# Rebalancing the projection phase: projection job order, three-way bf16 split, squares, row statistics and constant-row DMAs across the engines

A Trainium2 kernel in raw Bass, reviewed for correctness before it was run.

## The reference

~~~python
import numpy as np
import jax
import jax.numpy as jnp
def _softmax(x, axis=-1):
    return jax.nn.softmax(x, axis=axis)
def _gelu(x):
    return jax.nn.gelu(x, approximate=True)
def _silu(x):
    return jax.nn.silu(x)
def _sigmoid(x):
    return jax.nn.sigmoid(x)
def _layernorm(x, axis=-1, eps=1e-05):
    m = jnp.mean(x, axis=axis, keepdims=True)
    v = jnp.var(x, axis=axis, keepdims=True)
    return (x - m) / jnp.sqrt(v + eps)
def _scatter_add(tgt, idx, src, axis=0):
    return tgt.at[idx].add(src)
def _segment_sum(src, seg, n):
    return jax.ops.segment_sum(src, seg, n)
kernel_name = 'mk_xattn_ffn_d1_seqx_r4_236a9b'
def setup_inputs(seed: int=0):
    np.random.seed(seed)
    _w = jnp.asarray
    def _rec_inputs():
        import jax
        import jax.numpy as jnp
        _rk = jax.random.key(seed)
        x = -0.0002928 + 1 * jax.random.normal(jax.random.fold_in(_rk, 1), (2, 1024, 256), jnp.float32)
        _lenS = 1024 - jax.random.randint(jax.random.fold_in(_rk, 7), (2,), 0, max(1, 1024 // 4) + 1, jnp.int32)
        _lenS2 = 154 - jax.random.randint(jax.random.fold_in(_rk, 8), (2,), 0, max(1, 154 // 4) + 1, jnp.int32)
        _ctx_1024P = jax.random.normal(jax.random.fold_in(_rk, 11), (2, 16, 256), jnp.float32)
        _ctx_1024c = jax.random.dirichlet(jax.random.fold_in(_rk, 511), 0.3 * jnp.ones((16,), jnp.float32), (2, 154))
        _ctx_1024t = jnp.einsum('bsk,bkd->bsd', _ctx_1024c, _ctx_1024P)
        _ctx_1024t = _ctx_1024t * jax.lax.rsqrt(jnp.mean(jnp.square(_ctx_1024t)) + 1e-12) * 0.953939
        ctx_1024 = 0.000227908 + 0.99994 * (_ctx_1024t + 0.3 * jax.random.normal(jax.random.fold_in(_rk, 611), (2, 154, 256), jnp.float32))
        return (x, ctx_1024)
    x, ctx_1024 = _rec_inputs()
    def _L0_xattn_setup():
        import jax, jax.numpy as jnp
        import numpy as np
        HEADS = 16
        key = jax.random.key(seed)
        ks = jax.random.split(key, 6)
        b, n, m, dim = (2, 512, 128, 256)
        s = dim ** (-0.5)
        return {'x': jax.random.normal(ks[0], (b, n, dim), jnp.float32), 'mem': jax.random.normal(ks[1], (b, m, dim), jnp.float32), 'Wq': jax.random.normal(ks[2], (dim, dim), jnp.float32) * s, 'Wkv': jax.random.normal(ks[3], (dim, 2 * dim), jnp.float32) * s, 'Wout': jax.random.normal(ks[4], (dim, dim), jnp.float32) * s, 'bout': jnp.zeros((dim,), jnp.float32)}
    _L0_xattn_all = _L0_xattn_setup()
    _L0_xattn_in = {k: v for k, v in _L0_xattn_all.items() if k in ('Wq', 'Wkv', 'Wout', 'bout')}
    del _L0_xattn_all
    def _L0_ffn_setup():
        import jax, jax.numpy as jnp
        import numpy as np
        key = jax.random.key(seed)
        k0, k1, k2, k3 = jax.random.split(key, 4)
        B, S, D, F, E = (8, 512, 256, 512, 8)
        x = jax.random.normal(k0, (B, S, D), dtype=jnp.float32)
        Wg = jax.random.normal(k1, (D, E), dtype=jnp.float32) * 0.02
        W1 = jax.random.normal(k2, (E, D, F), dtype=jnp.float32) * 0.02
        W2 = jax.random.normal(k3, (E, F, D), dtype=jnp.float32) * 0.02
        return {'x': x, 'Wg': Wg, 'W1': W1, 'W2': W2}
    _L0_ffn_all = _L0_ffn_setup()
    _L0_ffn_in = {k: v for k, v in _L0_ffn_all.items() if k in ('Wg', 'W1', 'W2')}
    del _L0_ffn_all
    return {'x': x, 'ctx_1024': ctx_1024, 'L0_xattn_Wq': _L0_xattn_in['Wq'], 'L0_xattn_Wkv': _L0_xattn_in['Wkv'], 'L0_xattn_Wout': _L0_xattn_in['Wout'], 'L0_xattn_bout': _L0_xattn_in['bout'], 'L0_ffn_Wg': _L0_ffn_in['Wg'], 'L0_ffn_W1': _L0_ffn_in['W1'], 'L0_ffn_W2': _L0_ffn_in['W2']}
def reference(x, ctx_1024, L0_xattn_Wq, L0_xattn_Wkv, L0_xattn_Wout, L0_xattn_bout, L0_ffn_Wg, L0_ffn_W1, L0_ffn_W2):
    import jax
    import jax.numpy as jnp
    def _L0_xattn_ref(x, mem, Wq, Wkv, Wout, bout):
        import jax, jax.numpy as jnp
        import numpy as np
        HEADS = 16
        b, n, dim = x.shape
        h = HEADS
        d = dim // h
        scale = d ** (-0.5)
        mem_len = mem.shape[1]
        q = x @ Wq
        xc = jnp.concatenate((mem, x), axis=1)
        kv = xc @ Wkv
        k, v = jnp.split(kv, 2, axis=-1)
        def to_heads(t):
            bb, nn, _ = t.shape
            return t.reshape(bb, nn, h, d).transpose(0, 2, 1, 3)
        q, k, v = (to_heads(q), to_heads(k), to_heads(v))
        dots = jnp.einsum('bhid,bhjd->bhij', q, k) * scale
        j = dots.shape[-1]
        i_idx = jnp.arange(n)[:, None]
        j_idx = jnp.arange(j)[None, :]
        mask = j_idx > i_idx + mem_len
        dots = jnp.where(mask[None, None], -jnp.inf, dots)
        attn = jax.nn.softmax(dots, axis=-1)
        out = jnp.einsum('bhij,bhjd->bhid', attn, v)
        out = out.transpose(0, 2, 1, 3).reshape(b, n, dim)
        return out @ Wout + bout
    def _L0_ffn_ref(x, Wg, W1, W2):
        import jax, jax.numpy as jnp
        import numpy as np
        B, S, D = x.shape
        E = Wg.shape[1]
        T = B * S
        cap = max(1, T // E)
        xt = x.reshape(T, D)
        logits = xt @ Wg
        probs = jax.nn.softmax(logits, axis=-1)
        pT = probs.T
        _, top_idx = jax.lax.top_k(pT, cap)
        sel = jnp.zeros((E, T), dtype=bool).at[jnp.arange(E)[:, None], top_idx].set(True)
        masked = jnp.where(sel, pT, -jnp.inf)
        assigned = sel.any(axis=0)
        tok2exp = jnp.where(assigned, jnp.argmax(masked, axis=0), jnp.argmax(pT, axis=0))
        weights = jnp.take_along_axis(probs, tok2exp[:, None], axis=1)[:, 0]
        out = jnp.zeros_like(xt)
        for e in range(E):
            gate = jnp.where(tok2exp == e, weights, 0.0)
            h = jax.nn.gelu(xt @ W1[e], approximate=False) @ W2[e]
            out = out + gate[:, None] * h
        return out.reshape(B, S, D)
    x = x + _L0_xattn_ref(_layernorm(x, axis=-1), ctx_1024, L0_xattn_Wq, L0_xattn_Wkv, L0_xattn_Wout, L0_xattn_bout)
    x = x + _L0_ffn_ref(_layernorm(x, axis=-1), L0_ffn_Wg, L0_ffn_W1, L0_ffn_W2)
    return x
_drawn_inputs = setup_inputs
def setup_inputs(seed=0):
    import zlib
    import numpy as np
    out = dict(_drawn_inputs(seed))
    spreads = {'L0_xattn_bout': (0.0, 0.1)}
    factors = {'L0_ffn_Wg': 4.095, 'L0_ffn_W1': 3.907, 'L0_ffn_W2': 3.83}
    for name, (base, spread) in spreads.items():
        noise = np.random.default_rng([zlib.crc32(name.encode()), seed]).standard_normal(out[name].shape)
        drawn = base * np.exp(spread * noise) if base else spread * noise
        out[name] = jnp.asarray(drawn.astype(out[name].dtype))
    for name, factor in factors.items():
        out[name] = (out[name] * factor).astype(out[name].dtype)
    return out
~~~

## The kernel before

This version passed the check below.

Parts that the change does not touch are left out, as marked.

~~~python
from contextlib import ExitStack
import concourse.bass as bass
from concourse import mybir
F32 = mybir.dt.float32
BF16 = mybir.dt.bfloat16
I32 = mybir.dt.int32
U32 = mybir.dt.uint32
U16 = mybir.dt.uint16
ALU = mybir.AluOpType
ACT = mybir.ActivationFunctionType
AX = mybir.AxisListType
P = 128
NB = 2
S = 1024
M = 154
D = 256
KT = D // P
H = 16
HD = D // H
NG = 4
GH = H // NG
J = M + S
JT = -(-J // P)
JP = JT * P
QT = S // P
T = NB * S
TT = T // P
E = 8
F = 512
FT = F // P
CAP = T // E
NS = (T + E * (P - 1)) // P + 1
SCALE = float(HD) ** -0.5
EPS = 1e-5
NPROD = 6
QPART = [0, 0, 1, 1, 0, 2]
KPART = [0, 1, 0, 1, 2, 0]
LAG = 7
NPIECES = 10
NREM = 3
XW = 2 * D
RING = 4
NST = 3
NS = -(-NS // RING) * RING
NS_MOST = (T // P + E // 2) // RING * RING
NOWHERE = 1 << 20
KROWS = NPROD * HD
SROWS = KROWS + 2
VC = 32
SAFE = 70.0
NEG = -1.0e30
def first_query(t):
    return max(0, t * P - M)
STEP_TILES = [[0], [5, 6], [4, 7], [3, 8, 9], [1], [2]]
assert sorted(sum(STEP_TILES, [])) == list(range(JT))
STEPS = []
# ... lines 57 to 63 left out
NSTEP = len(STEPS)
# ... lines 65 to 72 left out
NPIECE = sum(len(max_pieces(qt)) for qt in range(QT))
# ... lines 74 to 80 left out
def halves(pieces):
    cut = min(range(1, len(pieces)), key=lambda i: abs(sum(p[2] - p[1] for p in pieces[:i]) - sum(p[2] - p[1] for p in pieces[i:])))
    return pieces[:cut], pieces[cut:]
VALUE_PIECES = [halves(sorted(((t, a, z, c0 - q0) for (t, q0, c0) in step for (a, z) in split_at_bank(q0, S)),
                              key=lambda p: -p[1])) for step in STEPS]
def xattn_ffn(nc, x, ctx, Wq, Wkv, Wout, bout, Wg, W1, W2, out, rows_d, qd, kd, force_shift=False):
    es = ExitStack()
    with es:
        def sb(name, shape, dt=F32):
            return es.enter_context(nc.sbuf_tensor(name, shape, dt))
        def sem(name):
            return es.enter_context(nc.semaphore(name))
        xres = sb("xres", [P, TT, D])
        wts = sb("wts", [P, E * KT * F + E * FT * D])
        w1_sb = wts[:, 0:E * KT * F]
        w2_sb = wts[:, E * KT * F:]
        VN = NB * JT * D
        v_all = wts[:, E * KT * F + E * FT * D - VN:].rearrange("p (b t n) -> p b t n", b=NB, t=JT)
        E_EARLY = (E * FT * D - VN) // (FT * D)
        piece = w1_sb[:, 0:NPIECES * 3 * 512 // 2].bitcast(BF16).rearrange("p (a c n) -> p a c n", a=NPIECES, c=3)
        piece_f = sb("piece_f", [P, 2304])
        sq = piece_f[:, 0:NREM * 256].bitcast(BF16).rearrange("p (a n) -> p a n", a=NREM)
        bsum = piece_f[0:1, NREM * 256:NREM * 256 + KT * P]
        mx = piece_f[:, 0:GH * QT * 3].rearrange("p (h q j) -> p h q j", h=GH, q=QT)
        c0 = GH * QT * 3
        mrow = piece_f[:, c0:c0 + GH * QT].rearrange("p (h q) -> p h q", h=GH)
        c0 += GH * QT
        shift = piece_f[:, c0:c0 + GH * QT].bitcast(BF16).rearrange("p (q h c) -> p q h c", q=QT, h=GH)
        c0 += GH * QT
        shiftT = piece_f[0:2 * GH, c0:c0 + S // 2].bitcast(BF16)
        mid = sb("mid", [P, NB * NG * S])
        xcT = mid[:, 0:NB * KT * JP].rearrange("p (b k n) -> p b k n", b=NB, k=KT)
        oT = mid[:, :].rearrange("p (b g n) -> p b g n", b=NB, g=NG)
        c0 = NB * KT * JP
        bias = mid[:, c0:c0 + D]
        c0 += D
        icol = mid[:, c0:c0 + P].bitcast(I32)
        ic2 = mid[:, c0 + P:c0 + 2 * P].bitcast(I32)
        q_st = [sb(f"q_st{i}", [SROWS, GH, S], BF16) for i in range(2)]
        k_st = [sb(f"k_st{i}", [SROWS, GH, JP], BF16) for i in range(2)]
        v_st = [sb(f"v_st{i}", [P, JT, GH, VC]) for i in range(2)]
        flat_t = sb("pbuf", [P, TT * XW])
# ... lines 123 to 159 left out
        ps = es.enter_context(nc.psum_tensor("ps", [P, 4096], F32))
# ... lines 161 to 240 left out
        fx_ready = sem("fx_ready")
        fx_done = sem("fx_done")
        fh_ready = sem("fh_ready")
        fg_done = sem("fg_done")
        fw_done = sem("fw_done")
        fy_ready = sem("fy_ready")
        fy_done = sem("fy_done")
        def jobs_of(b):
            q = [[("q", b, m, n0, 512) for n0 in range(0, S, 512)] for m in range(KT)]
            k = [[("k", b, m, n0, min(512, J - n0)) for n0 in range(0, J, 512)] for m in range(KT)]
            v = [("v", b, t) for t in range(0, JT, 2)]
            flip = [[("t", b, q4, c) for c in range(KT)] for q4 in range(2)]
            jobs = [("c", b)] + flip[0] + [q[0][0], v[0], k[0][0], v[1]] + flip[1]
            if b == 0:
                return jobs + [q[0][1], k[0][1], k[0][2], q[1][0], v[2], q[1][1], v[3], k[1][0], v[4], k[1][1], k[1][2]]
            return (jobs + [("n", 0), q[0][1], k[0][1], k[0][2], q[1][0], v[2], q[1][1], k[1][0], k[1][1], k[1][2], v[3], v[4]]
                    + [("n", 1)])
        JOBS = jobs_of(0) + jobs_of(1)
        NBK = 8
        def job_bank(jn):
            return bank((jn - len(JOBS)) % NBK)
        def flipped(b, end):
            return b * (1 + 2 * KT) + 1 + (KT * (min(end - M - 1, S - 1) // 512 + 1) if end > M else 0)
        QK = [n for n, j in enumerate(JOBS) if j[0] in "qk"]
        TR = [n for n, j in enumerate(JOBS) if j[0] in "tc"]
        VJ = [n for n, j in enumerate(JOBS) if j[0] == "v"]
        PER_HALF = 5
        PER_B = PER_HALF * KT
        def n2_col(i):
            kind, b, m, n0, w = JOBS[QK[i]]
            return b * PER_B + m * PER_HALF + n0 // 512 + (0 if kind == "q" else S // 512)
        assert sorted(n2_col(i) for i in range(len(QK))) == list(range(len(QK)))
        def stores(slot, n):
            return len([i for i in range(n) if i % NPIECES == slot])
        work_at = [0]
        def work(n):
# ... lines 277 to 291 left out
        TE = TT * E
# ... lines 293 to 335 left out
        LOW = 14
        SHIFTS = [list(range(14, -1, -2)), list(range(LOW - 2, -1, -2))]
        ROUNDS = len(SHIFTS[0]) + len(SHIFTS[1])
# ... lines 339 to 349 left out
        def xt2_bank(t):
            return 0 if t + LAG >= TT + 2 and t % 2 else 6
        blk = es.enter_context(nc.Block())
        @blk.sync
        def _(sp):
            xr = x.rearrange("b (t p) d -> p (b t) d", p=P)
            n = TT // 4
            for i in range(4):
                sp.dma_start(xres[:, i * n:(i + 1) * n, :], xr[:, i * n:(i + 1) * n, :]).then_inc(x_in[i], 16)
                if i == 1:
                    sp.dma_start(wq_sb[:, :, :], Wq.rearrange("(k p) n -> p k n", p=P)).then_inc(w_in, 16)
                    sp.dma_start(wkv_sb[:, :, :], Wkv.rearrange("(k p) n -> p k n", p=P)).then_inc(w_in, 16)
            sp.dma_start(wout_sb[:, :, :], Wout.rearrange("(k p) n -> p k n", p=P)).then_inc(w2_small, 16)
            sp.dma_start(wg_sb[:, :, :], Wg.rearrange("(k p) n -> p k n", p=P)).then_inc(w2_small, 16)
            sp.dma_start(bias[:, :], bout.partition_broadcast(P)).then_inc(bias_in, 16)
            def store_pieces(i0, i1):
                for i in range(i0, i1):
                    kind, b, m, n0, w = JOBS[QK[i]]
                    sp.wait_ge(mid_done, i + 1)
                    sp.wait_ge(low_done, i + 1)
                    dst = (qd if kind == "q" else kd)[b, m, :, :, n0:n0 + w]
                    sp.dma_start(dst.rearrange("c p n -> p c n"), piece[:, i % NPIECES, :, 0:w]).then_inc(qk_out[i % NPIECES], 16)
            def stage(pa, b, m):
                for c in range(NPROD):
                    for st, src, part, w in ((q_st, qd, QPART, S), (k_st, kd, KPART, J)):
                        sp.dma_start(st[pa][c:KROWS:NPROD, :, 0:w],
                                     src[bass.ds(b, 1), bass.ds(m, 1), part[c], GH * HD * pa:GH * HD * (pa + 1), :]
                                     .rearrange("b m (r d) n -> d (b m r) n", d=HD)).then_inc(qk_in[pa], 16)
            def weights(es, which, dst, src, landed, k):
                for e in es:
                    sp.dma_start(dst[:, e * which:(e + 1) * which].rearrange("p (k n) -> p k n", k=k),
                                 src[e].rearrange("(k p) n -> p k n", p=P)).then_inc(landed, 16)
            def first_weights(es):
                weights(es, KT * F, w1_sb, W1, w1_in, KT)
# ... lines 384 to 386 left out
            for i in range(NPIECES):
                sp.wait_ge(qk_out[i], 16 * stores(i, PER_HALF))
            stage(0, 0, 0)
            store_pieces(PER_HALF, PER_B)
            stage(1, 0, 0)
            store_pieces(PER_B, 2 * PER_B)
            for i in range(NPIECES):
                sp.wait_ge(qk_out[i], 16 * stores(i, 2 * PER_B))
            def shift_rows(pa, g0):
                sp.wait_ge(flag_done, g0 // (2 * KT) + 1)
                fl = sp.value_load(flag[0:1, bass.ds(g0 // (2 * KT), 1)], min_val=0, max_val=1)
                with sp.If(fl > 0):
                    sp.wait_ge(shT_ask[pa], g0 // 2 + 1)
                    for r in range(GH):
                        sp.dma_start(q_st[pa][KROWS:SROWS, r, :], shiftT[2 * r:2 * r + 2, :]).then_inc(sh_in[pa], 16)
            sp.wait_ge(lo_done, len(QK))
            shift_rows(0, 0)
            first_weights(range(0, 3))
            for it in range(NG - 1):
                shift_rows(1, it * 2 + 1)
                sp.wait_ge(pv_done, it * (2 * NSTEP) + NSTEP + 2)
                stage(0, (it + 1) // 2, (it + 1) % 2)
                if it < 2:
# ... lines 410 to 412 left out
                shift_rows(0, it * 2 + 2)
                sp.wait_ge(pv_done, it * (2 * NSTEP) + 2 * NSTEP + 2)
                stage(1, (it + 1) // 2, (it + 1) % 2)
            shift_rows(1, 2 * NG - 1)
            sp.wait_ge(v_in, 2 * NG)
            second_weights(range(E_EARLY, E))
            for c in range(TT // 4):
                sp.wait_ge(xn2_done, 4 * c + 4)
                sp.dma_start(rows_d.rearrange("(t p) n -> p t n", p=P)[:, 4 * c:4 * c + 4, :],
                             rows[:, 4 * c:4 * c + 4, :]).then_inc(rows_sent, 16)
            for u in range(RING):
                sp.wait_ge(sent[u], 16 * (NS_MOST // RING))
            sp.wait_ge(texp_done, 2)
            fl = sp.value_load(more[0:1, 0:1], min_val=0, max_val=1)
            with sp.If(fl > 0):
                for u in range(RING):
                    sp.wait_ge(sent[u], 16 * (NS // RING))
        @blk.gpsimd
        def _(pool):
            nc.gpsimd.memset(ones_b[:, :], 1.0).then_inc(ones_made, 1)
            nc.gpsimd.memset(zeros_b[:, :], 0.0).then_inc(ones_made, 1)
            nc.gpsimd.memset(ident[:, :], 0.0).then_inc(ident_made, 1)
            pool.wait_ge(ident_made, 1)
            nc.gpsimd.affine_select(out=ident[:, :], in_=ident[:, :], compare_op=ALU.not_equal, fill=1.0,
                                    base=0, pattern=[[-1, P]], channel_multiplier=1).then_inc(ident_made, 1)
            nc.gpsimd.iota(icol, pattern=[[1, P]], base=0, channel_multiplier=0).then_inc(iota_made, 1)
            nc.gpsimd.iota(irow[:, :], pattern=[[0, 1]], base=0, channel_multiplier=1).then_inc(iota_made, 1)
            nc.gpsimd.iota(jint[:, :], pattern=[[1, 4]], base=0, channel_multiplier=0).then_inc(iota_made, 1)
            nc.gpsimd.iota(tok[:, :], pattern=[[P, TT]], base=1, channel_multiplier=1).then_inc(iota_made, 1)
            nc.gpsimd.iota(slot_no[:, :], pattern=[[P, NS]], base=NOWHERE, channel_multiplier=1).then_inc(iota_made, 1)
            made = 0
            for i in range(2):
                nc.gpsimd.memset(v_st[i][:, :, :, :], 0.0).then_inc(st_made, 1)
                nc.gpsimd.memset(k_st[i][0:KROWS, :, J:JP].bitcast(F32), 0.0).then_inc(st_made, 1)
                made += 2
            pool.wait_ge(st_made, made)
            for i in range(2):
                nc.gpsimd.memset(v_st[i][:, 0:JT - 1, :, HD:HD + 1], 1.0).then_inc(st_made, 1)
                made += 1
            pool.wait_ge(st_made, made)
            for i in range(2):
                nc.gpsimd.memset(v_st[i][0:J - (JT - 1) * P, JT - 1, :, HD:HD + 1], 1.0).then_inc(st_made, 1)
                made += 1
            pool.wait_ge(st_made, made)
            nc.gpsimd.memset(tri[:, :], 0.0).then_inc(tri_made, 1)
            pool.wait_ge(tri_made, 1)
            nc.gpsimd.affine_select(out=tri[:, :], in_=tri[:, :], compare_op=ALU.is_ge, fill=NEG,
                                    base=0, pattern=[[-1, P]], channel_multiplier=1).then_inc(tri_made, 1)
            nc.gpsimd.memset(zero1[:, :], 0).then_inc(tri_made, 1)
            def load_v(pa, b, m):
                g = 2 * m + pa
                nc.gpsimd.tensor_copy(v_st[pa][:, :, :, 0:HD],
                                      v_all[:, bass.ds(b, 1), :, bass.ds(g * (GH * HD), GH * HD)]
                                      .rearrange("p b t (h c) -> p (b t) h c", h=GH)).then_inc(v_in, 1)
            for i in range(len(QK)):
                w = JOBS[QK[i]][4]
                if i == PER_B + 1:
                    pool.wait_ge(vcopy_done, len(VJ) // 2)
                    for pa in range(2):
                        load_v(pa, 0, 0)
                pool.wait_ge(mid_done, i + 1)
                nc.gpsimd.tensor_tensor(piece[:, i % NPIECES, 2, 0:w], rem[:, i % NREM, 0:w],
                                        piece[:, i % NPIECES, 1, 0:w], ALU.subtract).then_inc(low_done, 1)
            pool.wait_ge(bias_in, 16)
            pool.wait_ge(xn_done, TT)
            for t in range(TT):
                nc.gpsimd.tensor_tensor(xres[:, t, :], xres[:, t, :], bias, ALU.add).then_inc(biased, 1)
            pool.wait_ge(vcopy_done, len(VJ))
            with pool.Fori(0, NG - 1) as it:
                for pa in range(2):
                    pool.wait_ge(pv_done, it * (2 * NSTEP) + NSTEP * (pa + 1) + 2)
                    load_v(pa, (it + 1) // 2, (it + 1) % 2)
            pool.wait_ge(idx_done, 2)
            pool.wait_ge(rows_sent, 16 * (TT // 4))
            pool.wait_ge(ot_ready, TT)
            def take(u, k, at):
                nc.gpsimd.tensor_tensor(take_ix[u][:, :], slot_tok[:, bass.ds(k, 1)], zero1[:, :], ALU.add).then_inc(took, 1)
                pool.wait_ge(took, at)
                pool.sem_inc(index_there, 1)
# ... lines 492 to 494 left out
            def give(u, k, at):
                pool.wait_ge(fy_done, k + 1 + 2)
                nc.gpsimd.tensor_tensor(give_ix[u][:, :], slot_tok[:, bass.ds(k, 1)], zero1[:, :], ALU.add).then_inc(took, 1)
                pool.wait_ge(took, at)
                pool.sem_inc(index_there, 1)
# ... lines 500 to 519 left out
            with pool.If(fl > 0):
                with pool.Fori(NS_MOST // RING, NS // RING) as it:
                    for u in range(RING):
                        take(u, it * RING + u, it * (2 * RING) + u + 1)
                    for u in range(RING):
                        pool.wait_ge(sent[u], it * 16)
                        give(u, it * RING + u, it * (2 * RING) + RING + u + 1)
        @blk.scalar
        def _(act):
            def root(c):
                act.wait_ge(ve_done, c + 1)
                nc.scalar.activation(rstd[:, 4 * c:4 * c + 4], ve[:, 4 * c:4 * c + 4], ACT.Sqrt).then_inc(sqrt_done, 1)
            act.dma_start(ctx_sb[:, :, 0, :], ctx[:, 0:P, :].rearrange("b p d -> p b d")).then_inc(ctx_in, 16)
            act.dma_start(ctx_sb[0:M - P, :, 1, :], ctx[:, P:M, :].rearrange("b p d -> p b d")).then_inc(ctx_in, 16)
            act.wait_ge(ones_made, 2)
            for i in range(2):
                act.dma_start(k_st[i][KROWS:SROWS, :, :].rearrange("p h n -> p (h n)").rearrange("p (a n) -> p a n", n=P),
                              ones_b[0:SROWS - KROWS, None, :].broadcast_to([SROWS - KROWS, GH * JP // P, P])).then_inc(ones_rows, 16)
                act.dma_start(q_st[i][KROWS:SROWS, :, :].rearrange("p h n -> p (h n)").rearrange("p (a n) -> p a n", n=P),
                              zeros_b[0:SROWS - KROWS, None, :].broadcast_to([SROWS - KROWS, GH * S // P, P])).then_inc(ones_rows, 16)
            root(0)
            nqk = nt = 0
            part_due = None
            def middle(i):
                w = JOBS[QK[i]][4]
                act.wait_ge(hi_done, i + 1)
                if i >= NREM:
                    act.wait_ge(norm_done, i - NREM + 1)
                nc.scalar.activation(sq[:, i % NREM, 0:w], piece[:, i % NPIECES, 0, 0:w], ACT.Square).then_inc(sq_done, 1)
                act.wait_ge(lo_done, i + 1)
                nc.scalar.copy(piece[:, i % NPIECES, 1, 0:w], rem[:, i % NREM, 0:w]).then_inc(mid_done, 1)
            for jn, job in enumerate(JOBS):
                if job[0] == "n":
                    continue
                act.wait_ge(proj_ready, jn + 1)
                bk, b = job_bank(jn), job[1]
                if job[0] == "t":
                    q4, k = job[2], job[3]
                    nc.scalar.copy(xcT[:, b, k, M + 512 * q4:M + 512 * q4 + 512], bk).then_inc(tr_done, 1)
                    nt += 1
                    if nt == KT:
                        root(1)
                elif job[0] == "c":
                    nc.scalar.copy(xcT[:, b, :, 0:M], bk[:, 0:KT * M].rearrange("p (k n) -> p k n", k=KT)).then_inc(tr_done, 1)
                elif job[0] == "v":
                    nc.scalar.copy(v_all[:, b, job[2]:job[2] + 2, :], bk.rearrange("p (t n) -> p t n", t=2)).then_inc(vcopy_done, 1)
                else:
                    w, sl = job[4], nqk % NPIECES
                    if nqk >= NPIECES:
                        act.wait_ge(qk_out[sl], 16 * (nqk // NPIECES))
                    nc.scalar.copy(piece[:, sl, 0, 0:w], bk[:, 0:w]).then_inc(hi_done, 1)
                if part_due is not None:
                    middle(part_due)
                    part_due = None
                if job[0] in "qk":
                    part_due = nqk
                    nqk += 1
                    if nqk == 3:
                        root(2)
                    if nqk == 6:
                        root(3)
                        nc.scalar.activation(warm[:, :], rstd[0:1, 0:1], ACT.Exp)
            assert part_due is None
            def exps(g0):
                for s in range(NSTEP):
                    c0 = STEPS[s][0][2]
                    c1 = STEPS[s][-1][2] + S - STEPS[s][-1][1]
                    for r in range(GH):
                        act.wait_ge(st_ready, (g0 * NSTEP + s) * GH + r + 1)
                        if r == 0:
                            act.wait_ge(pv_done, g0 * NSTEP + s + 1)
                        nc.scalar.activation(pbuf[:, s % 2, r, c0:c1], st_ps[(s * GH + r) % NST][:, c0:c1], ACT.Exp,
# ... lines 592 to 595 left out
            for t in range(TT + LAG + 1):
                if t >= 1 and t <= TT:
                    act.wait_ge(ont_ready, t)
                    if t >= 3:
                        act.wait_ge(wo_ready, t - 2)
                    nc.scalar.copy(onT_sb[:, (t - 1) % 2, :], bank(2 + (t - 1) % 2)[:, 0:D]).then_inc(ont_done, 1)
                if t >= 2 and (t - 2) % 4 == 3 and t - 2 < TT:
                    c = (t - 2) // 4
                    act.wait_ge(ve2_done, c + 1)
                    nc.scalar.activation(rstd[:, 4 * c:4 * c + 4], ve[:, 4 * c:4 * c + 4], ACT.Sqrt).then_inc(sqrt2_done, 1)
                u = t - LAG
                if 0 <= u < TT:
                    act.wait_ge(xt2_ready, u + 1)
                    if u >= 2:
                        act.wait_ge(lg_ready, u - 1)
                    nc.scalar.copy(xt2_sb[:, u % 2, :], bank(xt2_bank(u))[:, 0:D]).then_inc(xt2_done, 1)
            act.wait_ge(lsub_done, 1)
            nc.scalar.activation(r_probs, r_probs, ACT.Exp).then_inc(lexp_done, 1)
# ... lines 614 to 618 left out
            def ffn_w(pa, k):
                e = act.value_load(r_texp[0:1, bass.ds(k, 1)], min_val=0, max_val=E - 1)
                act.wait_ge(fh_ready, k + 1)
                nc.scalar.copy(w1c_sb[pa], w1_sb[:, bass.ds(e * (KT * F), KT * F)]).then_inc(fw_done, 1)
            def ffn_x(pa, k):
                act.wait_ge(fx_ready, k + 1)
                act.wait_ge(fh_ready, k + 1)
                nc.scalar.copy(xT_sb[pa], bank(pa)[:, 0:D]).then_inc(fx_done, 1)
            def ffn_h(pa, k):
                act.wait_ge(fh_ready, k + 1 + 2)
                act.wait_ge(fy_ready, k + 1)
                nc.scalar.activation(hT_sb[pa], bank(2 + pa), ACT.Gelu).then_inc(fg_done, 1)
            def tiles(k, last):
                for u in range(RING):
                    nxt = u < RING - 1 or not last
# ... lines 634 to 650 left out
        def _(pe):
# ... lines 652 to 655 left out
            def free_bank(jn):
# ... lines 657 to 660 left out
                elif jn in QK:
                    pe.wait_ge(lo_done, QK.index(jn) + 1)
                else:
                    pe.wait_ge(flag_done, JOBS[jn][1] + 1)
            for jn, job in enumerate(JOBS):
# ... lines 666 to 668 left out
                if job[0] == "t":
                    q4, k = job[2], job[3]
                    for i in range(4):
                        pe.wait_ge(xn_done, b * QT + 4 * q4 + i + 1)
                        last = nc.tensor.transpose(bk[:, i * P:(i + 1) * P],
                                                   xn[:, b * QT + 4 * q4 + i, k * P:(k + 1) * P], ident[:, :])
# ... lines 675 to 709 left out
            pe.wait_ge(low_done, len(QK))
            pe.wait_ge(ones_rows, 16 * 4)
            def scores(pa, s, r, g0):
                pe.wait_ge(exp_done, (g0 * NSTEP + s) * GH + r + 1)
# ... lines 714 to 717 left out
                last.then_inc(st_ready, 1)
            def values(pa, s, g0, half):
                pieces = VALUE_PIECES[s][half]
                if s == 0:
# ... lines 722 to 735 left out
            def maxima(pa, g0):
# ... lines 737 to 756 left out
                pe.wait_ge(sh_in[pa], g0 // 2 * (16 * GH) + 16 * GH)
            def values_before(half, pa, s, g0, before_g):
                if s > 0:
                    values(pa, s - 1, g0, half)
# ... lines 761 to 845 left out
            nc.tensor.matmul(bank(1)[:, 0:TE], before[:, :], r_hotb, start=True, stop=True)
            nc.tensor.matmul(bank(2)[:, 0:TE], ones_b[:, :], r_hotb, start=True, stop=True).then_inc(rank_ready, 1)
            keep_running(80)
            for t in range(TT):
# ... lines 850 to 880 left out
            def first(k, nth):
                ffn_xt(0, k, nth)
                ffn_w1(0, k)
                ffn_xt(1, k + 1, nth)
            def tiles(k, nth, last):
                for u in range(RING):
                    if u + 1 < RING or not last:
# ... lines 888 to 901 left out
        def _(v):
# ... lines 903 to 907 left out
            v.sem_inc(o_free, 1)
            v.sem_inc(fy_done, 2)
            for pa in range(2):
                v.sem_inc(mx_done[pa], 2)
            nc.vector.memset(xcT[:, :, :, J:JP], 0.0).then_inc(pad_done, 1)
            def statistics(t, src):
                seq(nc.vector.bn_stats(stats[:, t, :], src))
                nc.vector.bn_aggr(mv[:, t, :], stats[:, t, :]).then_inc(dve_step, 1)
                steps[0] += 1
            def variances(c, done):
                v.wait_ge(dve_step, steps[0])
                nc.vector.tensor_scalar_add(ve[:, 4 * c:4 * c + 4], mv[:, 4 * c:4 * c + 4, 1], EPS).then_inc(done, 1)
            def normalise(c, rooted, src, dst, done):
                a, w = rstd[:, 4 * c:4 * c + 4], nt1[:, 4 * c:4 * c + 4]
                v.wait_ge(rooted, c + 1)
                seq(nc.vector.reciprocal(a, a))
                seq(nc.vector.tensor_tensor(w, a, a, ALU.mult))
                seq(nc.vector.tensor_tensor(w, w, ve[:, 4 * c:4 * c + 4], ALU.mult))
                seq(nc.vector.tensor_scalar(w, w, -0.5, 1.5, ALU.mult, ALU.add))
                seq(nc.vector.tensor_tensor(a, a, w, ALU.mult))
                for t in range(4 * c, 4 * c + 4):
                    nc.vector.tensor_scalar(dst(t), src(t), mv[:, t, 0:1], rstd[:, t:t + 1],
                                            ALU.subtract, ALU.mult).then_inc(done, 1)
            def stats_in(c):
                v.wait_ge(x_in[c], 16)
                for t in range(4 * c, 4 * c + 4):
                    nc.vector.bn_stats(stats[:, t, :], xres[:, t, :]).then_inc(dve_step, 1)
                    steps[0] += 1
                v.wait_ge(dve_step, steps[0])
                for t in range(4 * c, 4 * c + 4):
                    nc.vector.bn_aggr(mv[:, t, :], stats[:, t, :]).then_inc(dve_step, 1)
                    steps[0] += 1
                variances(c, ve_done)
            def rows_in(c):
                normalise(c, sqrt_done, lambda t: xres[:, t, :], lambda t: xn[:, t, :], xn_done)
            stats_in(0)
            rows_in(0)
            stats_in(1)
            rows_in(1)
            def indices(op, val):
                if op is None:
                    seq(nc.vector.tensor_copy(fcol[:, :], icol))
                    seq(nc.vector.tensor_copy(frow[:, 0:1], irow[:, :]))
                else:
                    seq(nc.vector.tensor_scalar(ic2, icol, val, None, op))
                    seq(nc.vector.tensor_scalar(ir2[:, :], irow[:, :], val, None, op))
                    seq(nc.vector.tensor_copy(fcol[:, :], ic2))
                    seq(nc.vector.tensor_copy(frow[:, 0:1], ir2[:, :]))
            def head_constants():
                v.wait_ge(iota_made, 5)
                v.wait_ge(ident_made, 2)
# ... lines 959 to 961 left out
                v.wait_ge(heads_made, 1)
            def expert_constants():
                indices(ALU.bitwise_and, E - 1)
                seq(nc.vector.tensor_scalar(same_e[:, :], fcol[:, :], frow[:, 0:1], None, ALU.is_equal))
                indices(ALU.logical_shift_right, 3)
                seq(nc.vector.tensor_scalar(prev_e[:, :], fcol[:, :], frow[:, 0:1], None, ALU.is_gt))
                seq(nc.vector.tensor_tensor(prev_e[:, :], prev_e[:, :], same_e[:, :], ALU.mult))
            def order_constants():
                indices(None, 0)
                seq(nc.vector.tensor_scalar(before[:, :], fcol[:, :], frow[:, 0:1], None, ALU.is_gt))
                seq(nc.vector.tensor_scalar(seen[:, :], fcol[:, :], frow[:, 0:1], None, ALU.is_ge))
            def digit_constants():
                for i, sh in enumerate(SHIFTS[0] + SHIFTS[1]):
                    nc.vector.tensor_scalar(digit[:, i, :], jint[:, :], float(1 << sh), None, ALU.mult).then_inc(dve_step, 1)
                    steps[0] += 1
                v.wait_ge(dve_step, steps[0])
            def bound(b):
                v.wait_ge(norm_done, PER_B * (b + 1))
                for m in range(KT):
                    o = b * PER_B + m * PER_HALF
                    for c, (a, z) in enumerate([(o, o + 2), (o + 2, o + PER_HALF)]):
                        nc.vector.reduce_max(bpeak[:, b, m, c:c + 1], n2[:, a:z], AX.X).then_inc(bound_done, 1)
            def set_flag(b):
                jn = JOBS.index(("n", b))
                v.wait_ge(proj_ready, jn + 1)
                limit = (SAFE / SCALE) ** 2 if not force_shift else -1.0
                seq(nc.vector.tensor_copy(bsum, job_bank(jn)[0:1, 0:KT * P]))
                seq(nc.vector.tensor_tensor(bsum, bsum, job_bank(jn)[0:1, KT * P:2 * KT * P], ALU.mult))
                seq(nc.vector.reduce_max(bnd[0:1, 0:1], bsum, AX.X))
                nc.vector.tensor_scalar(flag[0:1, b:b + 1], bnd[0:1, 0:1], limit, None, ALU.is_gt).then_inc(flag_done, 1)
            DURING = {1: [lambda: stats_in(2)], 2: [lambda: rows_in(2)], 4: [lambda: stats_in(3)], 5: [lambda: rows_in(3)],
                      7: [head_constants], PER_B - 1: [lambda: bound(0)], PER_B + 2: [lambda: set_flag(0)],
                      PER_B + 3: [expert_constants], PER_B + 5: [order_constants], PER_B + 6: [digit_constants]}
            for i in range(len(QK)):
                kind, b, m, n0, w = JOBS[QK[i]]
                v.wait_ge(hi_done, i + 1)
                if i >= NREM:
                    v.wait_ge(low_done, i - NREM + 1)
                nc.vector.tensor_tensor(rem[:, i % NREM, 0:w], job_bank(QK[i])[:, 0:w],
                                        piece[:, i % NPIECES, 0, 0:w], ALU.subtract).then_inc(lo_done, 1)
                v.wait_ge(sq_done, i + 1)
                nc.vector.reduce_max(n2[:, n2_col(i):n2_col(i) + 1], sq[:, i % NREM, 0:w], AX.X).then_inc(norm_done, 1)
                for extra in DURING.get(i, []):
                    extra()
            bound(1)
            set_flag(1)
            def take_maxima(pa, g0):
                i = 0
                for r in range(GH):
                    for qt in range(QT):
                        for j, (c0, w) in enumerate(max_pieces(qt)):
                            v.wait_ge(mx_ready[pa], (g0 // 2) * (GH * NPIECE) + i + 1)
                            nc.vector.reduce_max(mx[:, r, qt, j:j + 1], st_ps[0][:, 512 * (i % 2):512 * (i % 2) + w],
                                                 AX.X).then_inc(mx_done[pa], 1)
                            i += 1
                v.wait_ge(mx_done[pa], (g0 // 2) * (GH * NPIECE) + GH * NPIECE + 2)
                hi = shift[:, :, :, 0].rearrange("p q h -> p h q")
                nc.vector.tensor_reduce(mrow, mx, AX.X, ALU.max, negate=True).then_inc(sh_done[pa], 1)
                v.wait_ge(sh_done[pa], g0 // 2 * 3 + 1)
                nc.vector.tensor_copy(hi, mrow[:, :, :]).then_inc(sh_done[pa], 1)
# ... lines 1022 to 1059 left out
            def normalise_heads(t):
# ... lines 1061 to 1065 left out
                nc.vector.tensor_tensor(on_sb[:, t % 2, :].rearrange("p (h c) -> p h c", c=HD), src[:, :, 0:HD],
                                        rec[:, t % 2, :, None].broadcast_to([P, H, HD]), ALU.mult).then_inc(on_done, 1)
            for t in range(TT + 2):
                if t < TT:
                    normalise_heads(t)
                u = t - 2
                if u >= 0:
                    v.wait_ge(wo_ready, u + 1)
                    nc.vector.tensor_tensor(rows[:, u, D:2 * D], xres[:, u, :], bank(4 + u % 2)[:, 0:D], ALU.add).then_inc(x1_done, 1)
                    v.wait_ge(x1_done, u + 1)
                    statistics(u, rows[:, u, D:2 * D])
# ... lines 1077 to 1093 left out
            seq(nc.vector.reduce_max(r_max, lg, AX.X))
            nc.vector.tensor_tensor(pr, lg, r_max[:, :, None].broadcast_to([P, TT, E]), ALU.subtract).then_inc(lsub_done, 1)
            v.wait_ge(lexp_done, 1)
            seq(nc.vector.reduce_sum(r_max, pr, AX.X))
            seq(nc.vector.reciprocal(r_max, r_max))
            nc.vector.tensor_tensor(pr, pr, r_max[:, :, None].broadcast_to([P, TT, E]), ALU.mult).then_inc(probs_done, 1)
            v.wait_ge(pt_ready, 1)
            seq(nc.vector.tensor_copy(r_PT, bank(0)[:, 0:P]))
# ... lines 1102 to 1215 left out
_INS = ["x", "ctx_1024", "L0_xattn_Wq", "L0_xattn_Wkv", "L0_xattn_Wout", "L0_xattn_bout",
        "L0_ffn_Wg", "L0_ffn_W1", "L0_ffn_W2"]
_OUTS = [((NB, S, D), "float32")]
_SCRATCH = [("token_rows", (T, XW), F32),
            ("q_cut", (NB, KT, 3, P, S), BF16),
            ("k_cut", (NB, KT, 3, P, J), BF16)]
def kernel(**inputs):
# ... lines 1223 to 1227 left out
    for name in _INS:
        a = _np.ascontiguousarray(inputs[name])
        arrays[f"in_{name}"] = a
        args.append(nc.dram_tensor(f"in_{name}", a.shape, mybir.dt.from_np(a.dtype), kind="ExternalInput").ap())
    for i, (shape, dtype) in enumerate(_OUTS):
        args.append(nc.dram_tensor(f"out_{i}", shape, mybir.dt.from_np(_np.dtype(dtype)), kind="ExternalOutput").ap())
    for name, shape, dtype in _SCRATCH:
        args.append(nc.dram_tensor(name, shape, dtype, kind="Internal").ap())
# ... lines 1236 to 1239 left out
~~~

## The change

The change takes work off the scalar engine while the query, key and value projections run. GpSimd now rounds the middle bf16 part of each piece from `rem`, so the scalar engine only copies the high part and squares it, and six square slots let it run ahead of the vector engine. The four DMAs that set the constant rows of `q_st` and `k_st` move to the sync queue, and a dummy `Sqrt` brings in the activation table early. Batch 1's value jobs move later, and the remaining row statistics and normalisation are cut into smaller steps between vector pieces.

~~~diff
--- before.py
+++ after.py
@@ -37,8 +37,9 @@
 KPART = [0, 1, 0, 1, 2, 0]
 LAG = 7
 NPIECES = 10
 NREM = 3
+NSQ = 6
 XW = 2 * D
 RING = 4
 NST = 3
 NS = -(-NS // RING) * RING
@@ -98,10 +99,10 @@
         v_all = wts[:, E * KT * F + E * FT * D - VN:].rearrange("p (b t n) -> p b t n", b=NB, t=JT)
         E_EARLY = (E * FT * D - VN) // (FT * D)
         piece = w1_sb[:, 0:NPIECES * 3 * 512 // 2].bitcast(BF16).rearrange("p (a c n) -> p a c n", a=NPIECES, c=3)
         piece_f = sb("piece_f", [P, 2304])
-        sq = piece_f[:, 0:NREM * 256].bitcast(BF16).rearrange("p (a n) -> p a n", a=NREM)
-        bsum = piece_f[0:1, NREM * 256:NREM * 256 + KT * P]
+        sq = piece_f[:, 0:NSQ * 256].bitcast(BF16).rearrange("p (a n) -> p a n", a=NSQ)
+        bsum = piece_f[0:1, NSQ * 256:NSQ * 256 + KT * P]
         mx = piece_f[:, 0:GH * QT * 3].rearrange("p (h q j) -> p h q j", h=GH, q=QT)
         c0 = GH * QT * 3
         mrow = piece_f[:, c0:c0 + GH * QT].rearrange("p (h q) -> p h q", h=GH)
         c0 += GH * QT
@@ -249,13 +250,14 @@
             q = [[("q", b, m, n0, 512) for n0 in range(0, S, 512)] for m in range(KT)]
             k = [[("k", b, m, n0, min(512, J - n0)) for n0 in range(0, J, 512)] for m in range(KT)]
             v = [("v", b, t) for t in range(0, JT, 2)]
             flip = [[("t", b, q4, c) for c in range(KT)] for q4 in range(2)]
-            jobs = [("c", b)] + flip[0] + [q[0][0], v[0], k[0][0], v[1]] + flip[1]
             if b == 0:
-                return jobs + [q[0][1], k[0][1], k[0][2], q[1][0], v[2], q[1][1], v[3], k[1][0], v[4], k[1][1], k[1][2]]
-            return (jobs + [("n", 0), q[0][1], k[0][1], k[0][2], q[1][0], v[2], q[1][1], k[1][0], k[1][1], k[1][2], v[3], v[4]]
-                    + [("n", 1)])
+                return ([("c", b)] + flip[0] + [q[0][0], v[0], k[0][0], v[1]] + flip[1]
+                        + [q[0][1], k[0][1], k[0][2], q[1][0], v[2], q[1][1], v[3], k[1][0], v[4], k[1][1], k[1][2]])
+            return ([("c", b)] + flip[0] + [q[0][0], k[0][0]] + flip[1]
+                    + [("n", 0), q[0][1], v[0], k[0][1], k[0][2], q[1][0], q[1][1], k[1][0], k[1][1], v[1], k[1][2], v[2], v[3], v[4],
+                       ("n", 1)])
         JOBS = jobs_of(0) + jobs_of(1)
         NBK = 8
         def job_bank(jn):
             return bank((jn - len(JOBS)) % NBK)
@@ -361,8 +363,14 @@
                     sp.dma_start(wkv_sb[:, :, :], Wkv.rearrange("(k p) n -> p k n", p=P)).then_inc(w_in, 16)
             sp.dma_start(wout_sb[:, :, :], Wout.rearrange("(k p) n -> p k n", p=P)).then_inc(w2_small, 16)
             sp.dma_start(wg_sb[:, :, :], Wg.rearrange("(k p) n -> p k n", p=P)).then_inc(w2_small, 16)
             sp.dma_start(bias[:, :], bout.partition_broadcast(P)).then_inc(bias_in, 16)
+            sp.wait_ge(ones_made, 2)
+            for i in range(2):
+                sp.dma_start(k_st[i][KROWS:SROWS, :, :].rearrange("p h n -> p (h n)").rearrange("p (a n) -> p a n", n=P),
+                             ones_b[0:SROWS - KROWS, None, :].broadcast_to([SROWS - KROWS, GH * JP // P, P])).then_inc(ones_rows, 16)
+                sp.dma_start(q_st[i][KROWS:SROWS, :, :].rearrange("p h n -> p (h n)").rearrange("p (a n) -> p a n", n=P),
+                             zeros_b[0:SROWS - KROWS, None, :].broadcast_to([SROWS - KROWS, GH * S // P, P])).then_inc(ones_rows, 16)
             def store_pieces(i0, i1):
                 for i in range(i0, i1):
                     kind, b, m, n0, w = JOBS[QK[i]]
                     sp.wait_ge(mid_done, i + 1)
@@ -469,8 +477,10 @@
                 if i == PER_B + 1:
                     pool.wait_ge(vcopy_done, len(VJ) // 2)
                     for pa in range(2):
                         load_v(pa, 0, 0)
+                pool.wait_ge(lo_done, i + 1)
+                nc.gpsimd.tensor_copy(piece[:, i % NPIECES, 1, 0:w], rem[:, i % NREM, 0:w]).then_inc(mid_done, 1)
                 pool.wait_ge(mid_done, i + 1)
                 nc.gpsimd.tensor_tensor(piece[:, i % NPIECES, 2, 0:w], rem[:, i % NREM, 0:w],
                                         piece[:, i % NPIECES, 1, 0:w], ALU.subtract).then_inc(low_done, 1)
             pool.wait_ge(bias_in, 16)
@@ -528,27 +538,21 @@
         def _(act):
             def root(c):
                 act.wait_ge(ve_done, c + 1)
                 nc.scalar.activation(rstd[:, 4 * c:4 * c + 4], ve[:, 4 * c:4 * c + 4], ACT.Sqrt).then_inc(sqrt_done, 1)
+            act.wait_ge(ones_made, 1)
+            nc.scalar.activation(warm[:, :], ones_b[0:1, 0:1], ACT.Sqrt)
             act.dma_start(ctx_sb[:, :, 0, :], ctx[:, 0:P, :].rearrange("b p d -> p b d")).then_inc(ctx_in, 16)
             act.dma_start(ctx_sb[0:M - P, :, 1, :], ctx[:, P:M, :].rearrange("b p d -> p b d")).then_inc(ctx_in, 16)
-            act.wait_ge(ones_made, 2)
-            for i in range(2):
-                act.dma_start(k_st[i][KROWS:SROWS, :, :].rearrange("p h n -> p (h n)").rearrange("p (a n) -> p a n", n=P),
-                              ones_b[0:SROWS - KROWS, None, :].broadcast_to([SROWS - KROWS, GH * JP // P, P])).then_inc(ones_rows, 16)
-                act.dma_start(q_st[i][KROWS:SROWS, :, :].rearrange("p h n -> p (h n)").rearrange("p (a n) -> p a n", n=P),
-                              zeros_b[0:SROWS - KROWS, None, :].broadcast_to([SROWS - KROWS, GH * S // P, P])).then_inc(ones_rows, 16)
             root(0)
             nqk = nt = 0
             part_due = None
-            def middle(i):
+            def square(i):
                 w = JOBS[QK[i]][4]
                 act.wait_ge(hi_done, i + 1)
-                if i >= NREM:
-                    act.wait_ge(norm_done, i - NREM + 1)
-                nc.scalar.activation(sq[:, i % NREM, 0:w], piece[:, i % NPIECES, 0, 0:w], ACT.Square).then_inc(sq_done, 1)
-                act.wait_ge(lo_done, i + 1)
-                nc.scalar.copy(piece[:, i % NPIECES, 1, 0:w], rem[:, i % NREM, 0:w]).then_inc(mid_done, 1)
+                if i >= NSQ:
+                    act.wait_ge(norm_done, i - NSQ + 1)
+                nc.scalar.activation(sq[:, i % NSQ, 0:w], piece[:, i % NPIECES, 0, 0:w], ACT.Square).then_inc(sq_done, 1)
             for jn, job in enumerate(JOBS):
                 if job[0] == "n":
                     continue
                 act.wait_ge(proj_ready, jn + 1)
@@ -568,16 +572,16 @@
                     if nqk >= NPIECES:
                         act.wait_ge(qk_out[sl], 16 * (nqk // NPIECES))
                     nc.scalar.copy(piece[:, sl, 0, 0:w], bk[:, 0:w]).then_inc(hi_done, 1)
                 if part_due is not None:
-                    middle(part_due)
+                    square(part_due)
                     part_due = None
                 if job[0] in "qk":
                     part_due = nqk
                     nqk += 1
-                    if nqk == 3:
+                    if nqk == 4:
                         root(2)
-                    if nqk == 6:
+                    if nqk == 5:
                         root(3)
                         nc.scalar.activation(warm[:, :], rstd[0:1, 0:1], ACT.Exp)
             assert part_due is None
             def exps(g0):
@@ -916,31 +920,45 @@
                 steps[0] += 1
             def variances(c, done):
                 v.wait_ge(dve_step, steps[0])
                 nc.vector.tensor_scalar_add(ve[:, 4 * c:4 * c + 4], mv[:, 4 * c:4 * c + 4, 1], EPS).then_inc(done, 1)
-            def normalise(c, rooted, src, dst, done):
+            def refine(c, rooted):
                 a, w = rstd[:, 4 * c:4 * c + 4], nt1[:, 4 * c:4 * c + 4]
                 v.wait_ge(rooted, c + 1)
                 seq(nc.vector.reciprocal(a, a))
                 seq(nc.vector.tensor_tensor(w, a, a, ALU.mult))
                 seq(nc.vector.tensor_tensor(w, w, ve[:, 4 * c:4 * c + 4], ALU.mult))
                 seq(nc.vector.tensor_scalar(w, w, -0.5, 1.5, ALU.mult, ALU.add))
                 seq(nc.vector.tensor_tensor(a, a, w, ALU.mult))
-                for t in range(4 * c, 4 * c + 4):
+            def scale_rows(tiles, src, dst, done):
+                for t in tiles:
                     nc.vector.tensor_scalar(dst(t), src(t), mv[:, t, 0:1], rstd[:, t:t + 1],
                                             ALU.subtract, ALU.mult).then_inc(done, 1)
-            def stats_in(c):
+            def normalise(c, rooted, src, dst, done):
+                refine(c, rooted)
+                scale_rows(range(4 * c, 4 * c + 4), src, dst, done)
+            def stats_of(c):
                 v.wait_ge(x_in[c], 16)
                 for t in range(4 * c, 4 * c + 4):
                     nc.vector.bn_stats(stats[:, t, :], xres[:, t, :]).then_inc(dve_step, 1)
                     steps[0] += 1
+            def means_of(c):
                 v.wait_ge(dve_step, steps[0])
                 for t in range(4 * c, 4 * c + 4):
                     nc.vector.bn_aggr(mv[:, t, :], stats[:, t, :]).then_inc(dve_step, 1)
                     steps[0] += 1
                 variances(c, ve_done)
+            def stats_in(c):
+                stats_of(c)
+                means_of(c)
+            def scales_of(c):
+                refine(c, sqrt_done)
+            def rows_of(c, half):
+                scale_rows(range(4 * c + 2 * half, 4 * c + 2 * half + 2), lambda t: xres[:, t, :], lambda t: xn[:, t, :], xn_done)
             def rows_in(c):
-                normalise(c, sqrt_done, lambda t: xres[:, t, :], lambda t: xn[:, t, :], xn_done)
+                scales_of(c)
+                rows_of(c, 0)
+                rows_of(c, 1)
             stats_in(0)
             rows_in(0)
             stats_in(1)
             rows_in(1)
@@ -988,22 +1006,47 @@
                 seq(nc.vector.tensor_copy(bsum, job_bank(jn)[0:1, 0:KT * P]))
                 seq(nc.vector.tensor_tensor(bsum, bsum, job_bank(jn)[0:1, KT * P:2 * KT * P], ALU.mult))
                 seq(nc.vector.reduce_max(bnd[0:1, 0:1], bsum, AX.X))
                 nc.vector.tensor_scalar(flag[0:1, b:b + 1], bnd[0:1, 0:1], limit, None, ALU.is_gt).then_inc(flag_done, 1)
-            DURING = {1: [lambda: stats_in(2)], 2: [lambda: rows_in(2)], 4: [lambda: stats_in(3)], 5: [lambda: rows_in(3)],
-                      7: [head_constants], PER_B - 1: [lambda: bound(0)], PER_B + 2: [lambda: set_flag(0)],
-                      PER_B + 3: [expert_constants], PER_B + 5: [order_constants], PER_B + 6: [digit_constants]}
+            def between(i):
+                if i == 0:
+                    stats_of(2)
+                elif i == 1:
+                    means_of(2)
+                    stats_of(3)
+                elif i == 3:
+                    means_of(3)
+                    scales_of(2)
+                elif i == 4:
+                    rows_of(2, 0)
+                    rows_of(2, 1)
+                elif i == 5:
+                    scales_of(3)
+                    rows_of(3, 0)
+                elif i == 6:
+                    rows_of(3, 1)
+                elif i == 7:
+                    head_constants()
+                elif i == PER_B - 1:
+                    bound(0)
+                elif i == PER_B + 3:
+                    set_flag(0)
+                elif i == PER_B + 4:
+                    expert_constants()
+                elif i == PER_B + 6:
+                    order_constants()
+                elif i == PER_B + 8:
+                    digit_constants()
             for i in range(len(QK)):
                 kind, b, m, n0, w = JOBS[QK[i]]
                 v.wait_ge(hi_done, i + 1)
                 if i >= NREM:
                     v.wait_ge(low_done, i - NREM + 1)
                 nc.vector.tensor_tensor(rem[:, i % NREM, 0:w], job_bank(QK[i])[:, 0:w],
                                         piece[:, i % NPIECES, 0, 0:w], ALU.subtract).then_inc(lo_done, 1)
                 v.wait_ge(sq_done, i + 1)
-                nc.vector.reduce_max(n2[:, n2_col(i):n2_col(i) + 1], sq[:, i % NREM, 0:w], AX.X).then_inc(norm_done, 1)
-                for extra in DURING.get(i, []):
-                    extra()
+                nc.vector.reduce_max(n2[:, n2_col(i):n2_col(i) + 1], sq[:, i % NSQ, 0:w], AX.X).then_inc(norm_done, 1)
+                between(i)
             bound(1)
             set_flag(1)
             def take_maxima(pa, g0):
                 i = 0
~~~

## The check

The check is the build for the chip, then a run in the instruction-level simulator with its race detector on. The run must end, and the outputs must be finite and agree with the reference within bounds. The ways it can end:

A. it passes
B. a data race: two accesses to the same memory (SBUF, PSUM or DRAM) that nothing orders, a PSUM bank conflict among them
C. a semaphore race: a wait that different increments can meet, or an increment or clear that is not ordered with a wait and can change what the wait sees
D. deadlock or hang: instructions wait on each other for ever, whether the build finds the cycle, the simulator stops, or the run times out
E. NaN or inf turns up in an output or on the way
F. wrong values: finite, but they differ from the reference by more than the check allows
G. a read of memory that was never written or still holds another tile's data, or an access out of bounds
H. the build refuses the kernel: no space, an operand or instruction that the hardware rules do not allow, or a check of the builder such as low-precision accumulation
I. the chip stops the program with an error

## The review, before the run

**Middle part on GpSimd (riskiest).** `piece[..., 1, ...]` was written by the scalar engine and is now written by Pool after `pool.wait_ge(lo_done, i + 1)`.
- `lo_done` follows `hi_done`, and from piece 10 on the scalar engine's high copy waits `qk_out[sl]`. The old store has therefore read the slot before Pool writes it.
- Pool waits `mid_done` before its own subtract.
- `rem` has 3 slots. The vector engine waits `low_done >= i - 2`, which covers both Pool reads of piece i-3.
- SP waits `mid_done` and `low_done`; the high part is covered through `lo_done` and `hi_done`.

**A lost implication.** `mid_done` used to follow the `Square` on the scalar engine, so it also told SP that the square had read `piece`. Now it does not, and `first_weights` overwrites `piece` through `w1_sb`.
- `first_weights(range(0, 3))` covers columns 0 to 3071. A slot is 768 columns, so these are slots 0 to 3, last used by pieces 10 to 13.
- SP waits `lo_done` for all 20 pieces. Before piece 19 the vector engine has waited `sq_done >= 19`, so squares 0 to 18 are finished.
- Square 19 reads slot 9, columns 6912 to 7679, which only later weights reach. Those come after a `pv_done` wait. PE's ("n", 1) job precedes the attention phase and needs `bound(1)`, which waits `norm_done` 20.

This is the place that deserves the least trust, and it closes.

**Squares.** Six slots take 1536 columns and `bsum` takes 1536 to 1791 of 2304. `square(i)` waits `norm_done >= i - 5`, which is the reader of piece i-6. The shown overlays `mx` to `shiftT` end at column 672 and come after these uses. The other users of `piece_f` are not shown. `xn`, `rem`, `wq_sb`, `wkv_sb` and `ctx_sb` would add up to exactly 8192 columns, the size of `flat_t`, so an early occupant of `piece_f` is unlikely.

**Job order.** Both lists still total 42 jobs, so the bank formula is the same. The q/k order of batch 1 is unchanged, and so are the orders of v and of the flips, so `n2_col`, `flipped` and the store halves hold.
- ("n", 0) moves from job 29 to 27, and its bank is reused by job 35, which needs `flag_done` 1.
- `set_flag(0)` now follows piece 13 (job 30), whose square comes after job 31. Neither needs job 35.
- The last piece is job 37, and job 38 (a value job) runs its square, so `assert part_due is None` holds.
- The v jobs among the last eight precede v4, which was already last, so a wait that covers v4 covers them.

**Roots.** `root(2)`, after piece 3, needs `ve_done` 3 from `between(1)`, which needs square 1, already issued. `root(3)`, after piece 4, needs `ve_done` 4 from `between(3)`, which needs square 3, issued just before it. `between(3)` publishes the variances before it waits for `sqrt_done` 3. `xn_done` still rises in tile order to 16, by piece 6, before batch 1's flips need it.

**Vector same-engine order.** `means_of` waits `dve_step` for all earlier `bn_stats`. `refine` ends in a `seq`, so `scale_rows` reads a finished `rstd`. All keys in `between` are below 20 and each is used once.

**Constant rows.** SP waits `ones_made` 2. Four DMAs add 64 to `ones_rows`, and PE waits `16 * 4`. Rows 96 and 97 are disjoint from the staged rows and from Pool's pad memset. The x loads are issued before this wait, and Pool's two memsets that raise `ones_made` wait for nothing, so this wait closes no cycle.

**Warm-up.** `ones_made >= 1` is met first by the `ones_b` memset, since two Pool instructions complete in order; the full-count wait is on SP. `warm` is written by the same engine each time, with many synchronised steps between, and nobody reads it.

**Numerics.** Only the engine that rounds the middle part changes; the low part is still `rem` minus the stored middle. GpSimd touches only SBUF here, as the Trainium skill's PSUM page requires.

Chances: A 86, B 5, C 2, D 2, E 0.5, F 1.5, G 1, H 1.5, I 0.5.

Forecast: A

## The result

The version passed the check. It also gave the right result on a Trainium2 chip.

## An earlier try

An earlier version of this change failed with a data race:

~~~text
RaceCondition: Single-core race (core 0)
WRITE(out_0) without proper synchronization with prior op WRITE(out_0) that updates sent0 to 16, but this WRITE only waited on sent0 >= 0. Both are SDMA packets (numbered per (queue, engine) ring, over the whole run, in the order their producers registered them): prior is packets on SWDGE queue 0 (qPoolDynamic) engines 0,1 (#5 on engine 0); current is packets on SWDGE queue 0 (qPoolDynamic) engines 0,1 (#7 on engine 0): the two DMAs spray these bytes over their engines differently (or the simulator does not know which engine moves which byte of one of them, as for a DMA transpose, or for engin [cut]
Prior Instruction I-667 :  PL DMACopy out=[dt.float32@out_0_set:[[256, 2048], [1, 256]]] in=[dt.float32@mid_set+2048:[[8192, 128], [1, 256]], dt.uint32@give_ix0_set:[[1, 128], [1, 1]], R[Pool_val_2047_665]] queue=qPoolDynamic mode=Copy oob_is_err=False cce_op=AluOpType.bypass single_packet=False ant_dge_precooked=False  update:S[sent0]+=16
[cut]
~~~

From that version to this one:

~~~diff
--- before.py
+++ after.py
@@ -1025,21 +1025,21 @@
                 elif i == 6:
                     rows_of(3, 1)
                 elif i == 7:
                     head_constants()
                 elif i == PER_B - 1:
                     bound(0)
                 elif i == PER_B + 3:
                     set_flag(0)
                 elif i == PER_B + 4:
+                    expert_constants()
+                elif i == PER_B + 6:
                     order_constants()
-                elif i == PER_B + 6:
-                    expert_constants()
                 elif i == PER_B + 8:
                     digit_constants()
             for i in range(len(QK)):
                 kind, b, m, n0, w = JOBS[QK[i]]
                 v.wait_ge(hi_done, i + 1)
                 if i >= NREM:
                     v.wait_ge(low_done, i - NREM + 1)
                 nc.vector.tensor_tensor(rem[:, i % NREM, 0:w], job_bank(QK[i])[:, 0:w],
                                         piece[:, i % NPIECES, 0, 0:w], ALU.subtract).then_inc(lo_done, 1)
~~~

## Which parts matter

Each of these was run through the same check:

- the change without its part at lines 253 to 473 (from `jobs = [("c", b)] + flip[0] + [q[0][0], v[0], k[0][0], v[1]] + flip[1]`) of the kernel before: deadlocked ("DeadlockException: Deadlock detected! / simulate(): machine quiescent with 38 timeline(s) still parked — deadlock: /   core 0 I-1896: parked on SemWait { wait: SyncWait { sync_type: semaphore, id: 153, ant_name: Some("lo_done"), wait_mode: sem_ge_imm, wait_value: Some(4), wait_reg: None }, receive_overhead_ns: 12 }")

## Why

**Order of the constant builders.** An earlier try differed from this version only in `between`: `order_constants()` ran at `PER_B + 4` and `expert_constants()` at `PER_B + 6`. It failed with two unordered writes to `out_0`, the second having waited only for `sent0 >= 0`. This version runs expert, order, digit, which is the order of `DURING` in the kernel before, and it passes.

Both builders fill the shared scratch `fcol` and `frow` through `indices`. The expert builder ends with indices shifted right by 3, and `indices(None, 0)` in the order builder leaves the plain ones. Each builder refills the scratch before its own use, so the printed results do not depend on the order. The likely explanation is a later reader that expects the plain indices. With shifted ones, tokens could get wrong slots and two scatters could hit the same output row. That reader is not in the printed lines, and an overlap among the constants' buffers is not excluded. In either case the reported race would be a symptom far from its cause.

**Middle part on Pool.** Pool's copy is now the only printed producer of `mid_done`. It waits `pool.wait_ge(lo_done, i + 1)`, and the subtract after it waits `mid_done`. `rem` is safe because the vector engine waits `low_done` for piece i-3, after both Pool reads.

The run without lines 253 to 473 lacks this copy:
- In Pool's first trip `pool.wait_ge(mid_done, i + 1)` stands before the subtract that raises `low_done`, and nothing printed raises `mid_done`.
- In the vector engine's fourth trip, i = 3, the wait for `low_done >= 1` stands before the subtract that would make `lo_done` 4. So `lo_done` stays at 3.
- That fits the report of an instruction parked on `lo_done` 4. Of the printed waits, PE's `pe.wait_ge(lo_done, QK.index(jn) + 1)` can carry that value.

That run also lacks SP's constant-row DMAs, while the scalar engine's are already gone, so `ones_rows` would never reach 64. It says nothing about the job order on its own.

**Piece memory.** `mid_done` no longer implies that the square has read `piece`. `first_weights(range(0, 3))` overwrites slots 0 to 3, last used by pieces 10 to 13. SP first waits `sp.wait_ge(lo_done, len(QK))`, and before piece 19 the vector engine has waited `sq_done` 19.

**Roots.** `root(3)` follows `square(3)` at `nqk == 5`. It needs `between(3)`, which needs `sq_done` 4. At `nqk == 4` only squares 0 to 2 would have been issued, and the two engines would wait on each other (not run).

**Flag.** ("n", 0) is job 27. Job 35 takes its bank after `flag_done` 1, and job 35 is piece 18. `set_flag(0)` runs after piece 13. After piece 17 it would hang, because square 17 is issued only after job 35's copy (not run).

The evidence does not separate the gains or risks of the job order, the six square slots, the moved DMAs and the early `Sqrt`; each alone is not run.

## On a chip

The version gave the right result on a Trainium2 chip, so nothing known stays open, though one result does not cover every timing. The Trainium skill's GPSIMD page says that consecutive Pool instructions are no barrier between its cores; the new Pool copy and the subtract work on the same partitions and are separated by `pool.wait_ge(mid_done, i + 1)`, so by the code that hazard does not arise here.

## The review in hindsight

The forecast was right. The deciding step was to notice that moving `mid_done` to Pool drops the old guarantee that the square had finished, and to replace it by numbers: slots 0 to 3, pieces 10 to 13, `lo_done` 20 implying `sq_done` 19. The counts for job 27, job 35 and piece 13 also hold up.

There is one real gap. "All keys in `between` are below 20 and each is used once" checks that every step runs, not that the steps keep their relative order. The expert and order builders share `fcol` and `frow`, and the earlier try shows that swapping these two breaks the kernel. The printed code allowed that check: `DURING` lists expert, order, digit at `PER_B + 3`, `+ 5`, `+ 6`, and `between` keeps that order at `+ 4`, `+ 6`, `+ 8`. Making that comparison would have shown that the order of these three is unchanged, without the lines left out.

The remark that `between(3)` publishes its variances before waiting for `sqrt_done` 3 is true but not needed, since `root(2)` is issued earlier on the scalar engine.

## What to carry to other kernels

When steps are moved between loop trips, compare their relative order with the old one, above all for helpers that share scratch: a swap of two builders alone turned this kernel into one that failed. A reported race on an output written through computed indices may come from wrong indices, so look at the values as well as the semaphores. When the increment of a semaphore moves to another engine, make sure that exactly one producer remains and list what the old increment implied for every waiter; the run that left out the new producer, along with the new job order and SP's constant-row DMAs, deadlocked.
